# Expert-phase schedule rewritten around a two-room transposed-row buffer in PSUM, and the cross-attention pick table widened to 128 columns

A Trainium2 kernel in raw Bass, reviewed for correctness before it was run.

## The reference

~~~python
import numpy as np
import jax
import jax.numpy as jnp
def _softmax(x, axis=-1):
    return jax.nn.softmax(x, axis=axis)
def _gelu(x):
    return jax.nn.gelu(x, approximate=True)
def _silu(x):
    return jax.nn.silu(x)
def _sigmoid(x):
    return jax.nn.sigmoid(x)
def _layernorm(x, axis=-1, eps=1e-05):
    m = jnp.mean(x, axis=axis, keepdims=True)
    v = jnp.var(x, axis=axis, keepdims=True)
    return (x - m) / jnp.sqrt(v + eps)
def _scatter_add(tgt, idx, src, axis=0):
    return tgt.at[idx].add(src)
def _segment_sum(src, seg, n):
    return jax.ops.segment_sum(src, seg, n)
kernel_name = 'mk_decoder_postln_d1_seqx_r8_390068'
def setup_inputs(seed: int=0):
    np.random.seed(seed)
    _w = jnp.asarray
    def _rec_inputs():
        import jax
        import jax.numpy as jnp
        _rk = jax.random.key(seed)
        x = -0.0002928 + 1 * jax.random.normal(jax.random.fold_in(_rk, 1), (4, 256, 128), jnp.float32)
        _lenS = 256 - jax.random.randint(jax.random.fold_in(_rk, 7), (4,), 0, max(1, 256 // 4) + 1, jnp.int32)
        _lenS2 = 256 - jax.random.randint(jax.random.fold_in(_rk, 8), (4,), 0, max(1, 256 // 4) + 1, jnp.int32)
        _ctx_1024P = jax.random.normal(jax.random.fold_in(_rk, 11), (4, 16, 128), jnp.float32)
        _ctx_1024c = jax.random.dirichlet(jax.random.fold_in(_rk, 511), 0.3 * jnp.ones((16,), jnp.float32), (4, 256))
        _ctx_1024t = jnp.einsum('bsk,bkd->bsd', _ctx_1024c, _ctx_1024P)
        _ctx_1024t = _ctx_1024t * jax.lax.rsqrt(jnp.mean(jnp.square(_ctx_1024t)) + 1e-12) * 0.953939
        ctx_1024 = -1.39393e-06 + 0.999914 * (_ctx_1024t + 0.3 * jax.random.normal(jax.random.fold_in(_rk, 611), (4, 256, 128), jnp.float32))
        return (x, ctx_1024)
    x, ctx_1024 = _rec_inputs()
    def _L0_attn_setup():
        import jax, jax.numpy as jnp
        import numpy as np
        B, N, C, H = (2, 256, 128, 16)
        D = C // H
        EPS = 1e-12
        def l2norm(t):
            n = jnp.linalg.norm(t, axis=-1, keepdims=True)
            return t / jnp.maximum(n, EPS)
        key = jax.random.key(seed)
        k1, k2, k3 = jax.random.split(key, 3)
        x = jax.random.normal(k1, (B, N, C), dtype=jnp.float32)
        qkv_w = jax.random.normal(k2, (3 * C, C), dtype=jnp.float32) * (1.0 / np.sqrt(C))
        temperature = jnp.ones((H, 1, 1), dtype=jnp.float32)
        proj_w = jax.random.normal(k3, (C, C), dtype=jnp.float32) * (1.0 / np.sqrt(C))
        proj_b = jnp.zeros((C,), dtype=jnp.float32)
        return {'x': x, 'qkv_w': qkv_w, 'temperature': temperature, 'proj_w': proj_w, 'proj_b': proj_b}
    _L0_attn_all = _L0_attn_setup()
    _L0_attn_in = {k: v for k, v in _L0_attn_all.items() if k in ('qkv_w', 'temperature', 'proj_w', 'proj_b')}
    del _L0_attn_all
    def _L0_xattn_setup():
        import jax, jax.numpy as jnp
        import numpy as np
        import math
        D_MODEL = 128
        NUM_HEADS = 16
        MAX_LEN = 256
        D_HEAD = D_MODEL // NUM_HEADS
        BATCH = 2
        SEQ = 256
        def _skew(QEr):
            B, H, R, C = QEr.shape
            padded = jnp.pad(QEr, ((0, 0), (0, 0), (0, 0), (1, 0)))
            reshaped = padded.reshape(B, H, C + 1, R)
            return reshaped[:, :, 1:, :]
        root = jax.random.key(seed)
        ks = jax.random.split(root, 10)
        s = 1.0 / math.sqrt(D_MODEL)
        return {'query': jax.random.normal(ks[0], (BATCH, SEQ, D_MODEL), jnp.float32), 'key': jax.random.normal(ks[1], (BATCH, SEQ, D_MODEL), jnp.float32), 'value': jax.random.normal(ks[2], (BATCH, SEQ, D_MODEL), jnp.float32), 'Wq': jax.random.normal(ks[3], (D_MODEL, D_MODEL), jnp.float32) * s, 'bq': jax.random.normal(ks[4], (D_MODEL,), jnp.float32) * s, 'Wk': jax.random.normal(ks[5], (D_MODEL, D_MODEL), jnp.float32) * s, 'bk': jax.random.normal(ks[6], (D_MODEL,), jnp.float32) * s, 'Wv': jax.random.normal(ks[7], (D_MODEL, D_MODEL), jnp.float32) * s, 'bv': jax.random.normal(ks[8], (D_MODEL,), jnp.float32) * s, 'Er': jax.random.normal(ks[9], (MAX_LEN, D_HEAD), jnp.float32)}
    _L0_xattn_all = _L0_xattn_setup()
    _L0_xattn_in = {k: v for k, v in _L0_xattn_all.items() if k in ('Wq', 'bq', 'Wk', 'bk', 'Wv', 'bv', 'Er')}
    del _L0_xattn_all
    def _L0_ffn_setup():
        import jax, jax.numpy as jnp
        import numpy as np
        DIM = 128
        HIDDEN = 512
        E = 8
        B, S = (2, 512)
        key = jax.random.key(seed)
        ks = jax.random.split(key, 8)
        sd = 1.0 / np.sqrt(DIM)
        sh = 1.0 / np.sqrt(HIDDEN)
        return {'x': jax.random.normal(ks[0], (B, S, DIM), dtype=jnp.float32), 'router_w': jax.random.uniform(ks[1], (DIM, E), jnp.float32, -sd, sd), 'router_b': jax.random.uniform(ks[2], (E,), jnp.float32, -sd, sd), 'w1': jax.random.uniform(ks[3], (E, DIM, 2 * HIDDEN), jnp.float32, -sd, sd), 'b1': jax.random.uniform(ks[4], (E, 2 * HIDDEN), jnp.float32, -sd, sd), 'w2': jax.random.uniform(ks[5], (E, HIDDEN, DIM), jnp.float32, -sh, sh), 'b2': jax.random.uniform(ks[6], (E, DIM), jnp.float32, -sh, sh)}
    _L0_ffn_all = _L0_ffn_setup()
    _L0_ffn_in = {k: v for k, v in _L0_ffn_all.items() if k in ('router_w', 'router_b', 'w1', 'b1', 'w2', 'b2')}
    del _L0_ffn_all
    return {'x': x, 'ctx_1024': ctx_1024, 'L0_attn_qkv_w': _L0_attn_in['qkv_w'], 'L0_attn_temperature': _L0_attn_in['temperature'], 'L0_attn_proj_w': _L0_attn_in['proj_w'], 'L0_attn_proj_b': _L0_attn_in['proj_b'], 'L0_xattn_Wq': _L0_xattn_in['Wq'], 'L0_xattn_bq': _L0_xattn_in['bq'], 'L0_xattn_Wk': _L0_xattn_in['Wk'], 'L0_xattn_bk': _L0_xattn_in['bk'], 'L0_xattn_Wv': _L0_xattn_in['Wv'], 'L0_xattn_bv': _L0_xattn_in['bv'], 'L0_xattn_Er': _L0_xattn_in['Er'], 'L0_ffn_router_w': _L0_ffn_in['router_w'], 'L0_ffn_router_b': _L0_ffn_in['router_b'], 'L0_ffn_w1': _L0_ffn_in['w1'], 'L0_ffn_b1': _L0_ffn_in['b1'], 'L0_ffn_w2': _L0_ffn_in['w2'], 'L0_ffn_b2': _L0_ffn_in['b2']}
def reference(x, ctx_1024, L0_attn_qkv_w, L0_attn_temperature, L0_attn_proj_w, L0_attn_proj_b, L0_xattn_Wq, L0_xattn_bq, L0_xattn_Wk, L0_xattn_bk, L0_xattn_Wv, L0_xattn_bv, L0_xattn_Er, L0_ffn_router_w, L0_ffn_router_b, L0_ffn_w1, L0_ffn_b1, L0_ffn_w2, L0_ffn_b2):
    import jax
    import jax.numpy as jnp
    def _L0_attn_ref(x, qkv_w, temperature, proj_w, proj_b):
        import jax, jax.numpy as jnp
        import numpy as np
        B, N, C, H = (2, 256, 128, 16)
        D = C // H
        EPS = 1e-12
        def l2norm(t):
            n = jnp.linalg.norm(t, axis=-1, keepdims=True)
            return t / jnp.maximum(n, EPS)
        b, n, c = x.shape
        qkv = jnp.einsum('bnc,fc->bnf', x, qkv_w)
        q, k, v = jnp.split(qkv, 3, axis=-1)
        q = l2norm(q)
        k = l2norm(k)
        q = q.reshape(b, n, H, D).transpose(0, 2, 1, 3)
        k = k.reshape(b, n, H, D).transpose(0, 2, 1, 3)
        v = v.reshape(b, n, H, D).transpose(0, 2, 1, 3)
        scale = 1.0 / np.sqrt(D)
        q = q * scale
        k = k * scale
        attn = jnp.einsum('bhnd,bhkd->bhnk', q, k)
        attn = attn / temperature
        attn = jax.nn.softmax(attn, axis=-1)
        out = jnp.einsum('bhnk,bhkd->bhnd', attn, v)
        out = out.transpose(0, 2, 1, 3).reshape(b, n, c)
        out = jnp.einsum('bnc,oc->bno', out, proj_w) + proj_b
        return out
    def _L0_xattn_ref(query, key, value, Wq, bq, Wk, bk, Wv, bv, Er):
        import jax, jax.numpy as jnp
        import numpy as np
        import math
        D_MODEL = 128
        NUM_HEADS = 16
        MAX_LEN = 256
        D_HEAD = D_MODEL // NUM_HEADS
        BATCH = 2
        SEQ = 256
        def _skew(QEr):
            B, H, R, C = QEr.shape
            padded = jnp.pad(QEr, ((0, 0), (0, 0), (0, 0), (1, 0)))
            reshaped = padded.reshape(B, H, C + 1, R)
            return reshaped[:, :, 1:, :]
        B, S, D = query.shape
        H, dh = (NUM_HEADS, D_HEAD)
        q = (jnp.einsum('bsd,ed->bse', query, Wq) + bq).reshape(B, S, H, dh).transpose(0, 2, 1, 3)
        k = (jnp.einsum('bsd,ed->bse', key, Wk) + bk).reshape(B, S, H, dh).transpose(0, 2, 1, 3)
        v = (jnp.einsum('bsd,ed->bse', value, Wv) + bv).reshape(B, S, H, dh).transpose(0, 2, 1, 3)
        start = MAX_LEN - S
        Er_s = Er[start:, :]
        QEr = jnp.einsum('bhsd,ld->bhsl', q, Er_s)
        Srel = _skew(QEr)
        QK = jnp.einsum('bhsd,bhtd->bhst', q, k)
        attn = (QK + Srel) / math.sqrt(dh)
        causal = jnp.tril(jnp.ones((S, S), dtype=bool))
        attn = jnp.where(causal[None, None], attn, -jnp.inf)
        attn = jax.nn.softmax(attn, axis=-1)
        out = jnp.einsum('bhst,bhtd->bhsd', attn, v)
        out = out.transpose(0, 2, 1, 3).reshape(B, S, D)
        return out
    def _L0_ffn_ref(x, router_w, router_b, w1, b1, w2, b2):
        import jax, jax.numpy as jnp
        import numpy as np
        DIM = 128
        HIDDEN = 512
        E = 8
        B, S = (2, 512)
        logits = jnp.einsum('bsd,de->bse', x, router_w) + router_b
        probs = jax.nn.softmax(logits, axis=-1)
        top1 = jnp.argmax(probs, axis=-1)
        out = jnp.zeros_like(x)
        for i in range(E):
            h = jnp.einsum('bsd,df->bsf', x, w1[i]) + b1[i]
            a, g = jnp.split(h, 2, axis=-1)
            y = jnp.einsum('bsh,hd->bsd', a * jax.nn.sigmoid(g), w2[i]) + b2[i]
            out = out + jnp.where((top1 == i)[..., None], y, 0.0)
        return out
    x = _layernorm(x + _L0_attn_ref(x, L0_attn_qkv_w, L0_attn_temperature, L0_attn_proj_w, L0_attn_proj_b), axis=-1)
    x = _layernorm(x + _L0_xattn_ref(x, ctx_1024, ctx_1024, L0_xattn_Wq, L0_xattn_bq, L0_xattn_Wk, L0_xattn_bk, L0_xattn_Wv, L0_xattn_bv, L0_xattn_Er), axis=-1)
    x = _layernorm(x + _L0_ffn_ref(x, L0_ffn_router_w, L0_ffn_router_b, L0_ffn_w1, L0_ffn_b1, L0_ffn_w2, L0_ffn_b2), axis=-1)
    return x
_drawn_inputs = setup_inputs
def setup_inputs(seed=0):
    import zlib
    import numpy as np
    out = dict(_drawn_inputs(seed))
    spreads = {'L0_attn_temperature': (1.0, 0.6), 'L0_attn_proj_b': (0.0, 0.1)}
    factors = {'L0_xattn_bk': 8.0, 'L0_ffn_b1': 3.694}
    for name, (base, spread) in spreads.items():
        noise = np.random.default_rng([zlib.crc32(name.encode()), seed]).standard_normal(out[name].shape)
        drawn = base * np.exp(spread * noise) if base else spread * noise
        out[name] = jnp.asarray(drawn.astype(out[name].dtype))
    for name, factor in factors.items():
        out[name] = (out[name] * factor).astype(out[name].dtype)
    return out
~~~

## The kernel before

This version passed the check below.

Parts that the change does not touch are left out, as marked.

~~~python
from contextlib import ExitStack
import concourse.bass as bass
from concourse import mybir
FP32 = mybir.dt.float32
BF16 = mybir.dt.bfloat16
I32 = mybir.dt.int32
U32 = mybir.dt.uint32
ALU = mybir.AluOpType
ACT = mybir.ActivationFunctionType
AX = mybir.AxisListType
NB, NT, C = 4, 256, 128
H, D = 16, 8
P = 128
TT = NT // P
NTK = NB * TT
HEADS_A_GROUP = 4
NG = H // HEADS_A_GROUP
VW = 32
NTERM = 6
SR = NTERM * D
QB = 32
NQB = NT // QB
OTHERS = slice(NT // 2, NT)
E, F = 8, 512
SLOTS = P
NTILE = NB * TT + E - 1
LN_EPS = 1e-5
MASKED = -1e30
ROW = C + 1
REGION = NB * NT
NMORE = NTILE - E
PARKED = NMORE + 1
OUTS = 4
BLANK_PIECES, BLANK_ROWS = 4, 9
WARMING = {"nm1": 15, "x2T": 2, "lg": 6, "rk": 4}
AT_ONCE = 2
AT_START = (5, 1, 14)
def steps_of(text):
    return tuple((stage, step, int(batch)) for stage, step, batch in (x.split(".") for x in text.split()))
ORDER = steps_of("""
# ... lines 41 to 73 left out
A_FILLS = {"A1.qkv": ("qkv0", "qkv1"), "A1.qkT": ("qkT",), "A2.pv1": ("pv0",), "A2.nm0": ("norm0",), "A2.k2T": ("k2T",),
           "A2.pv3": ("pv1",), "A2.nm1": ("norm1",), "A2.oT": ("oT",), "A2.proj": ("proj",), "A2.x1T": ("x1T",),
           "A2.q2T": ("q2T",), "A1.shT0": ("shiftT0",), "A1.shT1": ("shiftT1",)}
B_FILLS = {"B.v": ("v",), **{f"B.tr{q}": (f"tr{q}",) for q in range(NQB)}, "B.pv0": ("pv0",), "B.pv1": ("pv1",),
# ... lines 78 to 80 left out
IN_A = {use: n + 1 for n, use in enumerate(fills(A_FILLS))}
IN_B = {use: n + 1 for n, use in enumerate(fills(B_FILLS))}
SCORES = [(name, b, int(step[len(name):])) for stage, step, b in ORDER for name in (step.rstrip("0123456789"),)
          if (stage, name) in (("A1", "d"), ("A2", "st"))]
TURN = {use: n for n, use in enumerate(SCORES)}
# ... lines 86 to 97 left out
PACED_BY = {("A1", "qsin"): ("qs_in", 64, 0, 0), ("A1", "d"): ("sa_full", 16, 1, 1), ("A1", "shT0"): ("m_in0", 16, 0, 16),
            ("A1", "shT1"): ("m_in1", 16, 0, 16), ("A2", "st"): ("st_full", 16, 1, 1), ("A2", "q2T"): ("qz_in", 32, 0, 32),
            ("B", "sc"): ("sc_full", NQB, 1, 1)}
PACE = pace_points()
# ... lines 102 to 111 left out
def build(nc, x_rows, x_cols, ctx_cols, wqkv_t, temperature, wproj_t, proj_b, wq_t, bq, wk_t, bk, wv_t, bv,
          er_t, router_w, router_b, w1, b1_cols, w2, b2, out):
    ctx = ExitStack()
    with ctx:
        def one(ap):
            return ap.squeeze(0)
        def sb(name, shape, dt=FP32):
            return ctx.enter_context(nc.sbuf_tensor(name, shape, dt))
        def pb(name, shape, dt=FP32):
            return ctx.enter_context(nc.psum_tensor(name, shape, dt))
        def sem(name):
            return ctx.enter_context(nc.semaphore(name))
        def dram(name, shape, dt=FP32):
            return nc.dram_tensor(name, shape, dt, kind="Internal").ap()
# ... lines 126 to 154 left out
        EW = 400
# ... lines 156 to 197 left out
        Z = sb("Z", [P, H, NT], BF16)
        QZ = sb("QZ", [P, H, NT], BF16)
        KZ = sb("KZ", [P, H, NT], BF16)
# ... lines 201 to 216 left out
        rs2 = sb("rs2", [P, TT])
        x2 = sb("x2", [P, TT, ROW])
        x2T = sb("x2T", [P, NT])
        logits = sb("logits", [P, TT, E])
# ... lines 221 to 228 left out
        oh = sb("oh", [P, TT, E])
        ohb = sb("ohb", [P, TT, E], BF16)
        cnt = sb("cnt", [P, E])
        start = sb("start", [P, E])
        gt = sb("gt", [P, E, NTK - 1])
        sums = [sb(f"sums{k}", [P, E // 2 + E]) for k in range(4)]
        nti, ends = sums[0][:, E // 2:], sums[3][:, E // 2:]
        skip = sb("skip", [P, E])
        pos = sb("pos", [P, TT, E])
        mine = sb("mine", [P, TT, E])
        slotf = sb("slotf", [P, TT])
        slot = sb("slot", [P, TT], I32)
        le = sb("le", [P, NMORE, E])
        skips = sb("skips", [P, NMORE, E])
        tef = sb("tef", [P, NMORE])
        tef7 = sb("tef7", [P, NMORE])
        tile_e = sb("tile_e", [P, NMORE], I32)
        skipped = sb("skipped", [P, NMORE])
        tile_row = sb("tile_row", [P, NMORE], I32)
        QZr = QZ[:, :, :].rearrange("p h t -> p (h t)").bitcast(FP32)
        KZr = KZ[:, :, :].rearrange("p h t -> p (h t)").bitcast(FP32)
        def rooms(tile, spec):
            at, got = 0, []
            for n_, width in spec:
                got.append(tile[:, at:at + n_ * width].rearrange("p (n w) -> p n w", w=width))
                at += n_ * width
            return got
        blank = w1_sb[:, 3:5, :].rearrange("p e t -> p (e t)")[:, 0:BLANK_ROWS * ROW].rearrange("p (r c) -> p r c", c=ROW)
        flatP1 = P1[:, :, :, :, :].rearrange("p g k h q -> p (g k h q)")
        flatP2b = P2b[:, :, :, :].rearrange("p k h q -> p (k h q)")
        PICKS = 3 * H * SR
        picks = flatP2b[:, 0:PICKS].bitcast(BF16)
        pick_q, pick_k = (picks[:, i * PICKS:(i + 1) * PICKS].rearrange("p (w j m) -> p w j m", w=3, m=2 * SR) for i in range(2))
        WIDE = 2 * 64 - 2 * D
        wide_picks = w1_sb[:, 5:8, :].rearrange("p e t -> p (e t)").bitcast(BF16)[:, 0:3 * H * WIDE]
        pick_both = wide_picks.rearrange("p (w h m) -> p w h m", w=3, h=H)
        Q_BLOCKS = ((0, 0, 3, 1), (1, 3, 6, 2), (2, 4, 5, 1))
        K_BLOCKS = ((0, 2, 5, 1), (1, 0, 6, 5), (2, 1, 2, 1))
        def picked_blocks(table, part, g, first, past, step):
            blocks = table[:, part, :, g * SR:(g + 1) * SR].rearrange("p j (k d) -> p j k d", d=D)[:, :, first:past:step, :]
            of_heads = identb[:, :].rearrange("p (d g j) -> p g j d", g=2, d=D)[:, g, :, :]
            return blocks, of_heads.unsqueeze(2).broadcast_to(blocks.shape)
        odd_rows = sb("odd_rows", [P, 1])
        def as_fp32(tile):
            return tile[:, :, :].rearrange("p h t -> p (h t)").bitcast(FP32)
        wide, narrow = 2 * F, F // P * C
        more_w1 = [as_fp32(QS0)[:, 0:wide], as_fp32(QS0)[:, wide:2 * wide], as_fp32(KS0)[:, 0:wide], more_room[:, :]] \
            + [flatP2b[:, i * wide:(i + 1) * wide] for i in range(3)]
        more_w2 = [room.rearrange("p (k c) -> p k c", c=C) for room in
                   [as_fp32(QZ)[:, i * narrow:(i + 1) * narrow] for i in range(4)]
                   + [flatP2b[:, 3 * wide + i * narrow:3 * wide + (i + 1) * narrow] for i in range(2)] + [as_fp32(Z)[:, 2 * narrow:3 * narrow]]]
        more_b2 = as_fp32(KS2)[:, wide:wide + NMORE * C].rearrange("p (d c) -> p d c", c=C)
        xg, = rooms(KZr, ((NTILE, ROW),))
        act_, xgT, y, res3, early_rows, slot_no, at_slot = rooms(flatP1, ((2, F), (2, P), (OUTS, C), (2, C), (AT_ONCE, ROW), (AT_ONCE, P), (AT_ONCE * TT, P)))
        sg, = rooms(P2a[:, :, :].rearrange("p h q -> p (h q)"), ((2, F),))
        bias_cols = sb("bias_cols", [P, E, 2 * F // P])
        more_cols = sb("more_cols", [P, NMORE, 2 * F // P])
        b2_row = sb("b2_row", [P, E, C])
        xb2 = sb("xb2", [P, 2, C])
        hot = sb("hot", [P, NMORE, E])
        picked = KS2[:, :, :].rearrange("p h t -> p (h t)").bitcast(FP32)[:, 0:NMORE * 2 * F // P * E].rearrange("p (d k e) -> p d k e", k=2 * F // P, e=E)
        st3 = sb("st3", [P, 2, 6])
        mv3 = sb("mv3", [P, 2, 2])
        ve3 = sb("ve3", [P, 2])
        rs3 = sb("rs3", [P, 2])
        token = sb("token", [P, NTILE], I32)
        SA = pb("SA", [P, 2, 512])
        MA = pb("MA", [P, 512])
        SB = pb("SB", [P, 4, 512])
        MB = pb("MB", [P, 512])
        MAb = MA[:, :].bitcast(BF16)
        MBb = MB[:, :].bitcast(BF16)
        UP = ([SA[:, 0, :], SA[:, 1, :]], [SB[:, 0, :], SB[:, 1, :]])
        s = {n: sem(n) for n in (
# ... lines 303 to 309 left out
            "oh_ok", "slot_ok", "row_known", "te_ok", "scat", "bias_in", "more_cols_ok", "more_in0", "more_in1", "more_in2", "more_in3", "more_in4", "more_in5", "more_in6", "xb2_ok",
            "early_in", "slot_no_ok", "at_slot_ok", "xg_in0", "xg_in1", "xg_in2", "xg_in3", "xgT_full", "xgT_ok", "gate_full", "up_full", "sg_ok", "act_ok", "down_full", "res3_ok", "st3_ok", "mv3_ok",
            "ve3_ok", "rs3_ok", "x3_ok", "o_out0", "o_out1", "o_out2", "o_out3",
        )}
# ... lines 314 to 319 left out
        def turns(steps):
            for stage, step, b in ORDER:
                name, index = step.rstrip("0123456789"), step[len(step.rstrip("0123456789")):]
                if (stage, name) in steps:
                    steps[stage, name](b, *([int(index)] if index else []))
        def tile_steps(*work):
            for turn in range(-1, NTILE + 2):
                for offset, f in work:
                    if 0 <= turn + offset < NTILE:
                        f(turn + offset, (turn + offset) % 2)
        XG_GROUPS = (("xg_in0", 0, 1), ("xg_in1", 1, 3), ("xg_in2", 3, E), ("xg_in3", E, NTILE))
# ... lines 331 to 336 left out
        def _(sp):
# ... lines 338 to 355 left out
            Q_ROWS = (((0, 3, 0),), ((5, 1, 1),), ((3, 2, 1),))
            K_ROWS = (((2, 3, 0),), ((5, 1, 1),), ((0, 2, 1),))
# ... lines 358 to 453 left out
            for room in range(OUTS):
                sp.wait_ge(s[f"o_out{room}"], 16 * len(range(room, NTILE, OUTS)))
        @block.gpsimd
        def _(pool):
# ... lines 458 to 467 left out
            pool.wait_ge(s["ident_ok"], 1)
            g.tensor_copy(identb[:, :], ident[:, :]).then_inc(s["consts"], 1)
            link(g.memset(QS0[:, :, :].rearrange("p h t -> p (h t)").bitcast(U32), 0))
            link(g.memset(KS0[:, :, :].rearrange("p h t -> p (h t)").bitcast(U32), 0))
# ... lines 472 to 510 left out
            def late_constants(b):
# ... lines 512 to 519 left out
                link(g.iota(iota_t[:, :], pattern=[[1, NMORE]], base=0, channel_multiplier=0, allow_small_or_imprecise_dtypes=True))
                g.iota(iota_c[:, :], pattern=[[SLOTS, NTK - 1]], base=SLOTS, channel_multiplier=0, allow_small_or_imprecise_dtypes=True).then_inc(s["consts"], 1)
            def words(tile):
                return tile[:, :, :].rearrange("p h t -> p (h t)").bitcast(U32)
# ... lines 524 to 560 left out
            def scatter_rows(b):
                if b == NB - 1:
                    pool.wait_ge(s["early_in"], 16 * AT_ONCE)
                pool.wait_ge(s["slot_ok"], b + 1)
                for i in range(TT):
                    pool.indirect_dma_start(out=sorted_x, out_offset=bass.IndirectOffsetOnAxis(ap=slot[:, i:i + 1], axis=0),
                                            in_=x2[:, i, :], in_offset=None).then_inc(s["scat"], 16)
            turns({
                ("A1", "qkT"): late_constants, ("A1", "k"): constants,
# ... lines 570 to 574 left out
            })
            def root3(j, par):
                pool.wait_ge(s["ve3_ok"], j + 1)
                g.tensor_tensor(out=rs3[:, par:par + 1], in0=ve3[:, par:par + 1], in1=half[:, 0:1], op=ALU.pow).then_inc(s["rs3_ok"], 1)
            def rows_home(j, par):
                pool.wait_ge(s["x3_ok"], j + 1)
                pool.indirect_dma_start(out=out.rearrange("b t c -> (b t) c"),
# ... lines 582 to 586 left out
        def _(act):
            a = nc.scalar
            def copy(dst, src):
                return a.activation(dst, src, ACT.Copy)
            def a_out(b, use, dst, src):
                wait(act, "ma_full", a_full(b, use))
                copy(dst, src).then_inc(s["ma_free"], 1)
            def b_out(b, use, dst, src):
                wait(act, "mb_full", b_full(b, use))
                copy(dst, src).then_inc(s["mb_free"], 1)
            def qkv_out(b):
                wait(act, "qkn_ok", b)
                wait(act, "v1_ok", b)
                for i in range(TT):
                    a_out(b, f"qkv{i}", qkv[:, i, :], MA[:, 0:3 * C])
                    act.wait_ge(s["ma_free"], a_full(b, f"qkv{i}"))
                    for k in range(2):
# ... lines 604 to 606 left out
            def qkT_out(b):
                wait(act, "spa_ok", 3 * b)
                a_out(b, "qkT", qkT[:, :, :], MA[:, :].rearrange("p (w t) -> p w t", w=2))
            def stacked(b, hp):
                if hp == 0:
                    act.wait_ge(s["stack0_fill"], 1)
                    act.wait_ge(s["odd_ok"], 1)
                act.wait_ge(s["ex_full"], hp + 1)
                room = SB[:, hp % 4, :]
                copy(QS0[0:SR, column_a(0, hp), :], room[0:SR, 0:NT])
                a.activation(QS0[0:2 * SR, column_a(1, hp), :], room[0:2 * SR, 0:NT], ACT.Copy, scale=odd_rows[0:2 * SR, :])
                copy(KS0[0:2 * SR, hp, :], room[0:2 * SR, NT:2 * NT]).then_inc(s["ex_out"], 1)
            def values(b):
                if b == 0:
# ... lines 621 to 634 left out
            def weighed1(b, grp):
                if grp % 2:
                    a_out(b, f"pv{grp // 2}", OT1[:, :], MA[:, :])
            def first_heads(b, n):
                if n == 0:
                    act.wait_ge(s["sc_full"], (b - 1) * NQB)
                act.wait_ge(s["gt_full0"], n + 1)
                to, room = Zs[b % 2][:, 0:H // 2, 64 * n:64 * n + 64], SA[:, 0, :].rearrange("p (h q) -> p h q", q=64)
                copy(to[0:SR, :, 0:64:2], room[0:SR, :, 0:64:2])
                copy(to[64:64 + SR, :, 1:64:2], room[64:64 + SR, :, 1:64:2]).then_inc(s["first_ok"], 1)
            def rough(qb):
                return Sm if qb in (2, 3) else Sb
            def copy_scores(b, qb):
                act.wait_ge(s["sc_full"], b * NQB + qb + 1)
                if qb in (4, 5):
                    act.wait_ge(s["mb_full"], b_full(b, f"tr{qb - 4}"))
                if qb >= 6:
                    wait(act, "maxed", b * 4 + qb - 5)
                if qb < 2:
                    wait(act, "maxed", b * 4 + qb - 1)
                if qb in (2, 3) and b > 0:
                    wait(act, "mb_full", b_full(b - 1, f"tr{qb + 4}"))
                copy(rough(qb)[:, qb % 2, :], SB[:, banks_b(qb)[0], :]).then_inc(s["copied"], 1)
            def exp2(b, qb):
                act.wait_ge(s["shifted"], b * NQB + qb + 1)
                qs, at = slice(QB * (qb % 4), QB * (qb % 4) + QB), banks_b(qb)[0]
                if qb < 4:
                    a.activation(P2a[:, :, qs], SB[:, at, :].rearrange("p (h q) -> p h q", h=H), ACT.Exp)\
                        .then_inc(s["exp2"], 1)
                else:
                    a.activation(P2b[:, :, :, qs].rearrange("p k h q -> p (k h) q"),
                                 SB[:, at:at + 2, :].rearrange("p k (h q) -> p (k h) q", h=H), ACT.Exp).then_inc(s["exp2"], 1)
            def cross_query_rows(b, k):
                if k == 1:
                    act.wait_ge(s["pattern_ok"], 1)
                    copy(Z[:, :, :].rearrange("p h t -> p (h t)").bitcast(FP32), two_ones[:, :].broadcast_to([P, H * NT // 2])).then_inc(s["z_fill"], 1)
            act.wait_ge(s["picks_clear"], 1)
            act.wait_ge(s["consts"], 1)
            for part, begin, past, step in Q_BLOCKS:
                for g in range(2):
                    blocks, of_heads = picked_blocks(pick_q, part, g, begin, past, step)
                    ins = copy(blocks, of_heads)
            ins.then_inc(s["pick_q_ok"], 1)
            turns({
                ("A1", "qkv"): qkv_out, ("A1", "qkT"): qkT_out, ("A1", "ex"): stacked, ("A1", "vcp"): values, ("A1", "shT"): shifts, ("A1", "k"): cross_query_rows,
                ("A2", "st"): exp1, ("A2", "pv"): weighed1,
                ("A2", "oT"): lambda b: a_out(b, "oT", O1T[:, :], MA[:, 0:NT]),
                ("A2", "x1T"): lambda b: a_out(b, "x1T", x1T[:, :], MA[:, 0:NT]),
                ("B", "gt"): first_heads, ("B", "sc"): copy_scores, ("B", "sh"): exp2,
                ("B", "pv"): lambda b, qt: b_out(b, f"pv{qt}", OT2[:, :], MB[:, :]),
                ("B", "x2T"): lambda b: b_out(b, "x2T", x2T[:, :], MB[:, 0:NT]),
            })
            a.activation(early[:, :], early[:, :], ACT.Sigmoid)
            def column(j, k):
                return bias_cols[:, j, k:k + 1] if j < E else more_cols[:, j - E, k:k + 1]
            def rows_out(j, par):
                wait(act, "up_full", j - 1)
                act.wait_ge(s["xgT_full"], j + 1)
                copy(xgT[:, par, :], MA[:, 0:P]).then_inc(s["xgT_ok"], 1)
            def gate(j, par):
                if j == 0:
                    wait(act, "bias_in", 32)
                if j == E:
                    wait(act, "more_cols_ok", 1)
                wait(act, "act_ok", j - 1)
                act.wait_ge(s["gate_full"], j + 1)
                for k in range(F // P):
                    q = slice(k * P, (k + 1) * P)
                    a.activation(sg[:, par, q], UP[par][1][:, q], ACT.Sigmoid, bias=column(j, F // P + k))\
                        .then_inc(s["sg_ok"], 1)
            tile_steps((1, rows_out), (0, gate))
        @block.vector
        def _(dve):
            v = nc.vector
            n = [0]
            def link(ins):
                ins.then_inc(s["dchain"], 1)
                n[0] += 1
                dve.wait_ge(s["dchain"], n[0])
            def part_ok(ins, name, number):
                ins.then_inc(s[name], 1)
                wait(dve, name, number)
            def words(tile):
                return tile[:, :, :].rearrange("p h t -> p (h t)").bitcast(U32)
            TWO_ONES = 0x3F803F80
            v.memset(early[:, :], 0.0).then_inc(s["fill"], 1)
            v.memset(two_ones[:, :].bitcast(U32), TWO_ONES).then_inc(s["pattern_ok"], 1)
            v.memset(picks.bitcast(U32), 0).then_inc(s["picks_clear"], 1)
            dve.wait_ge(s["picks_clear"], 1)
            dve.wait_ge(s["consts"], 1)
            for part, begin, past, step in K_BLOCKS:
                for g in range(2):
                    blocks, of_heads = picked_blocks(pick_k, part, g, begin, past, step)
                    ins = v.tensor_copy(blocks, of_heads)
            ins.then_inc(s["pick_k_ok"], 1)
            dve.wait_ge(s["temp_in"], 16)
            link(v.reciprocal(temp[:, :], temp[:, :]))
            link(v.tensor_scalar(trow[:, :, :], temp[:, :].unsqueeze(1).broadcast_to([P, D, H]), 1.0 / D, None, ALU.mult))
            def value_ones(values_, name):
                link(v.memset(values_[:, :, :, :], 0.0))
                v.memset(values_[:, :, :, D:D + 1], 1.0).then_inc(s[name], 1)
            def split_er():
                link(v.memset(ErS[:, :].bitcast(U32), 0))
                link(v.memset(er_mask[:, :], MASKED))
# ... lines 739 to 802 left out
            def maxima(b, u):
                hp, qt = divmod(u, 2)
                dve.wait_ge(s["sa_full"], b * 16 + u + 1)
                v.tensor_reduce(out=negm1[:, hp // 4, qt, :, hp % 4], in_=SA[:, bank_a("d", b, u), :].rearrange("p (g k) -> p g k", g=2),
                                axis=AX.X, op=ALU.max, negate=True).then_inc(s["negm1_ok"], 1)
            def norm1(b, pair):
                dve.wait_ge(s["ma_full"], a_full(b, f"norm{pair}"))
# ... lines 810 to 819 left out
            def keys2(b):
                if b == 0:
                    dve.wait_ge(s["c_in"], 16 * 5)
                dve.wait_ge(s["ma_full"], a_full(b, "k2T"))
                v.tensor_scalar(qk2T[:, 1, :], MA[:, 0:NT], bk_col[:, :], None, ALU.add).then_inc(s["ma_free"], 1)
                dve.wait_ge(s["ma_free"], a_full(b, "k2T"))
                wait(dve, "pk_out", b * 48)
# ... lines 827 to 844 left out
            def last_heads(b, n):
# ... lines 846 to 849 left out
                v.tensor_copy(to[0:SR, :, 0:64:2], room[0:SR, :, 0:64:2])
                v.tensor_copy(to[64:64 + SR, :, 1:64:2], room[64:64 + SR, :, 1:64:2]).then_inc(s["last_ok"], 1)
            def first_queries(b):
                dve.wait_ge(s["qz_in"], b * 32 + 32)
# ... lines 854 to 858 left out
            def max_tiles(b, qb):
                if qb >= 4:
                    dve.wait_ge(s["copied"], b * NQB + qb + 1)
                    dve.wait_ge(s["mb_full"], b_full(b, f"tr{qb - 2}"))
                    v.tensor_tensor(out=Sm[:, qb % 2, :], in0=SB[:, 2 * (qb % 2) + 1, :], in1=Sb[:, qb % 2, :],
                                    op=ALU.max).then_inc(s["maxed"], 1)
            def maxima2(b, qb):
                dve.wait_ge(s["mb_full"], b_full(b, f"tr{qb}"))
                v.tensor_reduce(out=negm2[:, qb, :], in_=MBb[:, 0:512].rearrange("p (c k) -> p c k", c=4), axis=AX.X,
                                op=ALU.max, negate=True).then_inc(s["mb_free"], 1)
            def norm2(b, qt):
                dve.wait_ge(s["mb_full"], b_full(b, f"norm{qt}"))
# ... lines 871 to 880 left out
            TE = [P, TT, E]
# ... lines 882 to 933 left out
            def column(j, k):
                return bias_cols[:, j, k:k + 1] if j < E else more_cols[:, j - E, k:k + 1]
            def glu(j, par):
                wait(dve, "down_full", j - 1)
                dve.wait_ge(s["up_full"], j + 1)
# ... lines 939 to 943 left out
                ins.then_inc(s["act_ok"], 1)
            def residual3(j, par):
                wait(dve, "x3_ok", j - 1)
                wait_rows(dve, j)
# ... lines 948 to 952 left out
                dve.wait_ge(s["down_full"], j + 1)
                v.tensor_tensor(out=res3[:, par, :], in0=SB[:, 2 + par, 0:C], in1=xb2[:, par, :], op=ALU.add).then_inc(s["res3_ok"], 1)
                dve.wait_ge(s["res3_ok"], j + 1)
                v.bn_stats(st3[:, par, :], res3[:, par, :]).then_inc(s["st3_ok"], 1)
                dve.wait_ge(s["st3_ok"], j + 1)
                v.memset(pad[:, :], 0.0)
                v.bn_aggr(mv3[:, par, :], st3[:, par, :]).then_inc(s["mv3_ok"], 1)
                dve.wait_ge(s["mv3_ok"], j + 1)
                v.tensor_scalar(ve3[:, par:par + 1], mv3[:, par, 1:2], LN_EPS, None, ALU.add).then_inc(s["ve3_ok"], 1)
            def norm3(j, par):
                wait(dve, f"o_out{j % OUTS}", 16 * (j // OUTS))
                dve.wait_ge(s["rs3_ok"], j + 1)
# ... lines 965 to 972 left out
        def _(pe):
            mm = nc.tensor.matmul
            def tr(dst, src, idn):
                return nc.tensor.transpose(dst, src, idn)
            def a_box(b, use):
# ... lines 978 to 983 left out
            def project_x(b):
# ... lines 985 to 988 left out
                for i in range(TT):
                    a_box(b, f"qkv{i}")
                    mm(MA[:, 0:3 * C], xT[:, i * P:(i + 1) * P], wqkv[:, :], start=True, stop=True).then_inc(s["ma_full"], 1)
                    if b == 0:
                        stay_busy(AT_START[i + 1])
# ... lines 994 to 1030 left out
            def transpose_shifts(b, a):
                pe.wait_ge(s["negm1_ok"], b * 16 + 8 * a + 8)
                a_box(b, f"shiftT{a}")
                tr(MAb[0:TT * H // 2, 0:P], negm1[:, a, :, :, :].rearrange("p q g j -> p (q g j)"), identb[:, :]).then_inc(s["ma_full"], 1)
            def scores_t(b, u):
                hp, kt = divmod(u, 2)
                if u % 8 == 0:
                    pe.wait_ge(s[f"m_in{u // 8}"], b * 16 + 16)
                bank = score_bank("st", b, u)
                mm(SA[:, bank, :], KSs[b % 2][:, hp, kt * P:(kt + 1) * P], QSs[b % 2][:, column_a(0, hp):column_a(1, hp) + 1:4, :], start=True, stop=True).then_inc(s["st_full"], 1)
            def weigh1(b, grp):
                if grp == 0:
# ... lines 1043 to 1076 left out
            def project_q2(b):
                a_box(b, "q2T")
                mm(MA[:, 0:NT], wq[:, :], x1T[:, :], start=True, stop=True).then_inc(s["ma_full"], 1)
            def project_k2(b):
                pe.wait_ge(s["cT_in"], b * 16 + 16)
                a_box(b, "k2T")
                mm(MA[:, 0:NT], wk[:, :], cT[:, :], start=True, stop=True).then_inc(s["ma_full"], 1)
            def project_v2(b):
                b_box(b, "v")
# ... lines 1086 to 1104 left out
            def scores2(b, qb):
# ... lines 1106 to 1117 left out
                for kt in range(1 if qb < 4 else 2):
# ... lines 1119 to 1122 left out
                    for q in range(0, QB, 2):
                        w = NT - 1 - (QB * qb + q) + kt * P
                        last = mm(bank[:, :, q:q + 2], ErS[:, w:w + P], queries[:, :, QB * qb + q:QB * qb + q + 2],
                                  start=False, stop=False, skip_group_check=True)
                last.then_inc(s["sc_full"], 1)
            def transpose_scores(b, qb):
# ... lines 1129 to 1132 left out
                src = Sb if qb < 2 else Sm
                b_box(b, f"tr{qb}")
                for c in range(4):
                    last = tr(MBb[:, c * P:(c + 1) * P], src[:, qb % 2, c * P:(c + 1) * P], identb[:, :])
                last.then_inc(s["mb_full"], 1)
            def shift(b, qb):
                pe.wait_ge(s["mb_free"], b_full(b, f"tr{qb}") + 1)
                for kt in range(1 if qb < 4 else 2):
                    for c in range(4):
                        last = mm(SB[:, banks_b(qb)[kt], c * P:(c + 1) * P], negm2[:, qb, c:c + 1].broadcast_to([P, P]),
                                  identb[:, :], start=False, stop=True, skip_group_check=True)
                last.then_inc(s["shifted"], 1)
            def weigh2(b, qt):
                wait(pe, "exp2", b * NQB + 4 * qt + 4)
                b_box(b, f"pv{qt}")
                for grp in range(NG):
                    for kt in range(qt + 1):
                        for i in range(HEADS_A_GROUP):
                            h = grp * HEADS_A_GROUP + i
                            rhs = P2a[:, h, :] if qt == 0 else P2b[:, kt, h, :]
                            last = mm(MB[VW * i:VW * i + VW, grp * P:(grp + 1) * P], V2[:, kt, h, :], rhs,
                                      start=(kt == 0), stop=(kt == qt))
                last.then_inc(s["mb_full"], 1)
            def transpose_o2(b, qt):
                b_box(b, f"norm{qt}")
                for grp in range(NG):
                    last = tr(MB[:, grp * P:(grp + 1) * P], OT2[:, grp * P:(grp + 1) * P], ident[:, :])
                last.then_inc(s["mb_full"], 1)
            def x2_to_cols(b):
                pe.wait_ge(s["x2_ok"], b + 1)
                b_box(b, "x2T")
                for i in range(TT):
                    last = tr(MB[:, i * P:(i + 1) * P], x2[:, i, 0:C], ident[:, :])
                last.then_inc(s["mb_full"], 1)
            def router(b):
                b_box(b, "logits")
                for i in range(TT):
                    last = mm(MB[:, i * E:(i + 1) * E], x2T[:, i * P:(i + 1) * P], wr[:, :], start=True, stop=True)
                last.then_inc(s["mb_full"], 1)
            pe.wait_ge(s["ident_ok"], 1)
            pe.wait_ge(s["consts"], 1)
            def rank(b):
                pe.wait_ge(s["oh_ok"], b + 1)
                b_box(b, "ranks")
                mm(MB[:, 0:TT * E], before[:, :], ohb[:, :, :].rearrange("p t e -> p (t e)"), start=True, stop=False, skip_group_check=True)
                mm(MB[:, E:2 * E], ones_b[:, :], ohb[:, 0, :], start=False, stop=False, skip_group_check=True)
                for i in range(TT):
                    last = mm(MB[:, TT * E:(TT + 1) * E], ones_b[:, :], ohb[:, i, :], start=False, stop=(i == TT - 1), skip_group_check=True)
                last.then_inc(s["mb_full"], 1)
            def cross_constants(b):
# ... lines 1183 to 1186 left out
                if b == 0:
                    pe.wait_ge(s["w_in"], 16 * 5)
                    pe.wait_ge(s["fill"], 1)
                    pe.wait_ge(s["stack0_fill"], 1)
            def keep_busy(b, step):
                if b == NB - 1:
                    pe.wait_ge(s["ma_free"], len(IN_A))
                    for _ in range(WARMING[step]):
                        mm(MA[:, :], identb[:, :], Z[:, 0:2, :].rearrange("p h t -> p (h t)"), start=True, stop=True)
            def norm_then(b, qt):
                transpose_o2(b, qt)
                if qt == 1:
                    keep_busy(b, "nm1")
            def x2_then(b):
                x2_to_cols(b)
                keep_busy(b, "x2T")
            def router_then(b):
                router(b)
                keep_busy(b, "lg")
            def rank_then(b):
                rank(b)
                keep_busy(b, "rk")
            turns({
                ("A1", "qkv"): project_x, ("A1", "qkT"): transpose_q_k, ("A1", "ex"): stack_heads, ("A1", "d"): scores1, ("A1", "shT"): transpose_shifts,
                ("A1", "vcp"): first_weights, ("A2", "q2T"): project_q2,
                ("A2", "st"): scores_t, ("A2", "pv"): weigh1, ("A2", "nm"): transpose_o, ("A2", "oT"): o_to_cols,
                ("A2", "proj"): project_o, ("A2", "x1T"): x1_to_cols, ("A2", "k2T"): project_k2,
                ("B", "v"): project_v2, ("B", "gt"): stack_queries, ("B", "sc"): scores2, ("B", "tr"): transpose_scores, ("B", "sh"): shift,
                ("B", "pv"): weigh2, ("B", "nm"): norm_then, ("B", "x2T"): x2_then, ("B", "lg"): router_then,
                ("B", "rk"): rank_then,
            })
            pe.wait_ge(s["bigw"], 16 * 2 * E)
            def rows_to_cols(j, par):
                wait(pe, "xgT_ok", j)
                if j >= AT_ONCE:
                    wait_rows(pe, j)
                    tr(MA[:, 0:P], xg[:, j, 0:C], ident[:, :]).then_inc(s["xgT_full"], 1)
                    return
                pe.wait_ge(s["early_in"], 16 * AT_ONCE)
                pe.wait_ge(s["at_slot_ok"], j + 1)
                mm(MA[:, 0:P], early_rows[:, j, 0:C], ident[:, :], start=True, stop=False)
                for i in range(TT):
                    last = mm(MA[:, 0:P], x2[:, i, 0:C], at_slot[:, TT * j + i, :], start=False, stop=(i == TT - 1))
                last.then_inc(s["xgT_full"], 1)
            def up(j, par):
                if j >= E:
                    pe.wait_ge(s[f"more_in{j - E}"], 48)
                wait(pe, "act_ok", j - 1)
                pe.wait_ge(s["xgT_ok"], j + 1)
                weights = w1_sb[:, j, :] if j < E else more_w1[j - E]
                for bank, first, full in ((1, F, "gate_full"), (0, 0, "up_full")):
                    for k in range(F // P):
                        at = first + k * P
                        last = mm(UP[par][bank][:, k * P:(k + 1) * P], weights[:, at:at + P], xgT[:, par, :], start=True, stop=True)
                    last.then_inc(s[full], 1)
            def down(j, par):
                wait(pe, "res3_ok", j - 1)
                pe.wait_ge(s["act_ok"], j + 1)
                weights = w2_sb[:, j, :, :] if j < E else more_w2[j - E]
                for k in range(F // P):
                    last = mm(SB[:, 2 + par, 0:C], act_[:, par, k * P:(k + 1) * P], weights[:, k, :],
                              start=(k == 0), stop=(k == F // P - 1))
                last.then_inc(s["down_full"], 1)
            tile_steps((0, up), (1, rows_to_cols), (-1, down))
def kernel(**inputs):
    import numpy as np
    import concourse.bacc as bacc
    from concourse.bass_utils import run_bass_kernel_spmd as run
    def cols(a):
        return np.asarray(a).transpose(0, 2, 1)
    def by_part(w):
        w = np.asarray(w)
        return w.reshape((H, D) + w.shape[1:]).swapaxes(0, 1).reshape(w.shape)
    def even_odd_heads(w):
        w = np.asarray(w)
        return w.reshape((H // 2, 2, -1) + w.shape[1:]).swapaxes(0, 1).reshape(w.shape)
    i = {k: np.asarray(v) for k, v in inputs.items()}
    wq1, wk1, wv1 = np.split(i["L0_attn_qkv_w"], 3)
    arrays = {
        "x_rows": i["x"].reshape(NB, TT, P, C).transpose(0, 2, 1, 3),
        "x_cols": cols(i["x"]),
        "ctx_cols": cols(i["ctx_1024"]),
        "wqkv_t": np.concatenate([even_odd_heads(wq1), even_odd_heads(wk1), wv1]).T,
        "temperature": even_odd_heads(i["L0_attn_temperature"].reshape(H)),
        "wproj_t": i["L0_attn_proj_w"].T,
        "proj_b": i["L0_attn_proj_b"],
        "wq_t": by_part(i["L0_xattn_Wq"]).T,
        "bq": by_part(i["L0_xattn_bq"]),
        "wk_t": by_part(i["L0_xattn_Wk"]).T,
        "bk": by_part(i["L0_xattn_bk"]),
        "wv_t": i["L0_xattn_Wv"].T,
        "bv": i["L0_xattn_bv"],
        "er_t": i["L0_xattn_Er"].T,
        "router_w": i["L0_ffn_router_w"],
        "router_b": i["L0_ffn_router_b"],
        "w1": i["L0_ffn_w1"],
        "b1_cols": i["L0_ffn_b1"].reshape(E, 2 * F // P, P).transpose(2, 0, 1),
# ... lines 1284 to 1286 left out
    arrays = {k: np.ascontiguousarray(v) for k, v in arrays.items()}
    nc = bacc.Bacc("TRN2", target_bir_lowering=False, num_devices=1)
    args = [nc.dram_tensor("in_" + k, a.shape, FP32, kind="ExternalInput").ap() for k, a in arrays.items()]
    out = nc.dram_tensor("out", (NB, NT, C), FP32, kind="ExternalOutput").ap()
# ... lines 1291 to 1294 left out
~~~

## The change

The change lets the tensor engine bring the rows of a second expert tile into column form before the scalar engine has copied out the first. `MA` is split into two rooms of `P` columns chosen by tile parity, and the tensor engine's wait on `xgT_ok` is relaxed by one. The step lists of the tensor and scalar engines are written out by hand, so both early tiles are prepared first and later tiles run up, next rows, down. `WIDE` becomes `P`, so each stationary operand taken from `pick_both` spans all 128 columns.

~~~diff
--- before.py
+++ after.py
@@ -258,9 +258,9 @@
         flatP2b = P2b[:, :, :, :].rearrange("p k h q -> p (k h q)")
         PICKS = 3 * H * SR
         picks = flatP2b[:, 0:PICKS].bitcast(BF16)
         pick_q, pick_k = (picks[:, i * PICKS:(i + 1) * PICKS].rearrange("p (w j m) -> p w j m", w=3, m=2 * SR) for i in range(2))
-        WIDE = 2 * 64 - 2 * D
+        WIDE = P
         wide_picks = w1_sb[:, 5:8, :].rearrange("p e t -> p (e t)").bitcast(BF16)[:, 0:3 * H * WIDE]
         pick_both = wide_picks.rearrange("p (w h m) -> p w h m", w=3, h=H)
         Q_BLOCKS = ((0, 0, 3, 1), (1, 3, 6, 2), (2, 4, 5, 1))
         K_BLOCKS = ((0, 2, 5, 1), (1, 0, 6, 5), (2, 1, 2, 1))
@@ -689,9 +689,9 @@
                 return bias_cols[:, j, k:k + 1] if j < E else more_cols[:, j - E, k:k + 1]
             def rows_out(j, par):
                 wait(act, "up_full", j - 1)
                 act.wait_ge(s["xgT_full"], j + 1)
-                copy(xgT[:, par, :], MA[:, 0:P]).then_inc(s["xgT_ok"], 1)
+                copy(xgT[:, par, :], MA[:, par * P:(par + 1) * P]).then_inc(s["xgT_ok"], 1)
             def gate(j, par):
                 if j == 0:
                     wait(act, "bias_in", 32)
                 if j == E:
@@ -701,9 +701,16 @@
                 for k in range(F // P):
                     q = slice(k * P, (k + 1) * P)
                     a.activation(sg[:, par, q], UP[par][1][:, q], ACT.Sigmoid, bias=column(j, F // P + k))\
                         .then_inc(s["sg_ok"], 1)
-            tile_steps((1, rows_out), (0, gate))
+            for j in range(AT_ONCE):
+                rows_out(j, j % 2)
+            for j in range(NTILE):
+                gate(j, j % 2)
+                if AT_ONCE <= j + 2 < NTILE + 1 and j == 0:
+                    rows_out(2, 0)
+                elif j >= 2 and j + 1 < NTILE:
+                    rows_out(j + 1, (j + 1) % 2)
         @block.vector
         def _(dve):
             v = nc.vector
             n = [0]
@@ -1216,18 +1223,19 @@
                 ("B", "rk"): rank_then,
             })
             pe.wait_ge(s["bigw"], 16 * 2 * E)
             def rows_to_cols(j, par):
-                wait(pe, "xgT_ok", j)
+                wait(pe, "xgT_ok", j - 1)
+                room = MA[:, par * P:(par + 1) * P]
                 if j >= AT_ONCE:
                     wait_rows(pe, j)
-                    tr(MA[:, 0:P], xg[:, j, 0:C], ident[:, :]).then_inc(s["xgT_full"], 1)
+                    tr(room, xg[:, j, 0:C], ident[:, :]).then_inc(s["xgT_full"], 1)
                     return
                 pe.wait_ge(s["early_in"], 16 * AT_ONCE)
                 pe.wait_ge(s["at_slot_ok"], j + 1)
-                mm(MA[:, 0:P], early_rows[:, j, 0:C], ident[:, :], start=True, stop=False)
+                mm(room, early_rows[:, j, 0:C], ident[:, :], start=True, stop=False, skip_group_check=True)
                 for i in range(TT):
-                    last = mm(MA[:, 0:P], x2[:, i, 0:C], at_slot[:, TT * j + i, :], start=False, stop=(i == TT - 1))
+                    last = mm(room, x2[:, i, 0:C], at_slot[:, TT * j + i, :], start=False, stop=(i == TT - 1), skip_group_check=True)
                 last.then_inc(s["xgT_full"], 1)
             def up(j, par):
                 if j >= E:
                     pe.wait_ge(s[f"more_in{j - E}"], 48)
@@ -1246,9 +1254,21 @@
                 for k in range(F // P):
                     last = mm(SB[:, 2 + par, 0:C], act_[:, par, k * P:(k + 1) * P], weights[:, k, :],
                               start=(k == 0), stop=(k == F // P - 1))
                 last.then_inc(s["down_full"], 1)
-            tile_steps((0, up), (1, rows_to_cols), (-1, down))
+            for j in range(AT_ONCE):
+                rows_to_cols(j, j % 2)
+            for j in range(AT_ONCE):
+                up(j, j % 2)
+            down(0, 0)
+            for j in range(AT_ONCE, NTILE):
+                if j == AT_ONCE:
+                    rows_to_cols(j, j % 2)
+                up(j, j % 2)
+                if j + 1 < NTILE:
+                    rows_to_cols(j + 1, (j + 1) % 2)
+                down(j - 1, (j - 1) % 2)
+            down(NTILE - 1, (NTILE - 1) % 2)
 def kernel(**inputs):
     import numpy as np
     import concourse.bacc as bacc
     from concourse.bass_utils import run_bass_kernel_spmd as run
~~~

## The check

The check is the build for the chip, then a run in the instruction-level simulator with its race detector on. The run must end, and the outputs must be finite and agree with the reference within bounds. The ways it can end:

A. it passes
B. a data race: two accesses to the same memory (SBUF, PSUM or DRAM) that nothing orders, a PSUM bank conflict among them
C. a semaphore race: a wait that different increments can meet, or an increment or clear that is not ordered with a wait and can change what the wait sees
D. deadlock or hang: instructions wait on each other for ever, whether the build finds the cycle, the simulator stops, or the run times out
E. NaN or inf turns up in an output or on the way
F. wrong values: finite, but they differ from the reference by more than the check allows
G. a read of memory that was never written or still holds another tile's data, or an access out of bounds
H. the build refuses the kernel: no space, an operand or instruction that the hardware rules do not allow, or a check of the builder such as low-precision accumulation
I. the chip stops the program with an error

## The review, before the run

**MA, the two rooms.** This is the riskiest part. `MA = pb("MA", [P, 512])` in FP32 is 2 KiB per partition, exactly one PSUM bank. The rooms `MA[:, 0:128]` and `MA[:, 128:256]` are therefore disjoint in bytes but share a bank on all four quadrants.

The old `wait(pe, "xgT_ok", j)` held row step j until every earlier copy had left the bank. The new wait is `j - 1`:
- `rows_to_cols(0)` waits on no copy. Its last matmul raises `xgT_full` to 1.
- `rows_to_cols(1)` waits for `xgT_ok` >= 0, which is no wait. Its other waits, `early_in` and `at_slot_ok` >= 2, say nothing about ScalarE.
- `rows_out(0)` starts at `xgT_full` >= 1 and reads `MA[:, 0:128]`.

Three fp32 matmuls into `MA[:, 128:256]` thus follow directly on TensorE while ScalarE reads the other half. Nothing orders the pair. The Trainium skill's PSUM page says two engines on one bank and quadrant collide even at disjoint columns, and that the hardware does not arbitrate. `skip_group_check=True` concerns accumulation groups and orders nothing.

The rest of the kernel keeps engines that work at the same time in separate banks. `UP` puts gate and up in different banks. `down` spends a bank per parity, `SB[:, 2 + par, 0:C]`, on 128 columns.

**Later trips of MA.** `rows_to_cols(2)` follows `up(1)`, which waited for `xgT_ok` >= 2. For j >= 3, `rows_to_cols(j)` follows `up(j-1)`, which waited for `xgT_ok` >= j. All earlier copies are then finished, so the only exposed pair is `rows_to_cols(1)` against `rows_out(0)`. Reuse of the same half is safe: step j+2 needs `xgT_ok` >= j+1.

**xgT in SBUF.** `rows_out(j)` waits for `up_full` >= j-1, so `up(j-2)` has finished reading that parity. Safe.

**Coverage of steps.** NTILE is 8 + 7 = 15.
- ScalarE runs rows_out 0, 1, gate 0, rows_out 2, gate 1, gate 2, rows_out 3, and so on to gate 13, rows_out 14, gate 14. Each step runs once, in order.
- TensorE runs rows 0, 1, up 0, 1, down 0, rows 2, up 2, rows 3, down 1, up 3, rows 4, down 2, and ends with down 14. Each step runs once.

**Deadlock.**
- `down(0)` needs `act_ok` 1, which needs gate 0; that comes before `rows_out(2)` on ScalarE.
- `rows_out(2)` needs `xgT_full` 3, given by `rows_to_cols(2)` right after `down(0)`.
- `down(1)` needs gate 1, behind `rows_out(2)` only.
- Gate 2 needs `up(2)`, which needs `xgT_ok` 3, already given.
- `up(3)` needs `rows_out(3)`, behind gate 2.

The relative order of up and down is as before, so the unchanged vector program should still advance. No cycle found.

**sg, act_, UP and down banks.** Their waits on `act_ok`, `down_full` and `res3_ok` are unchanged and still match the order. Each semaphore touched has one producing engine, so no wait can be met by a different increment.

**Accumulation.** The first group's last matmul is issued before the second group's `start=True` clears the bank's bits. No open partial sum is lost. Each transpose writes its own room.

**WIDE.** The table needs 3 * 16 * 128 = 6144 bf16, and `w1_sb[:, 5:8, :]` offers 3 * 1024 fp32, or 6144 bf16. It fits exactly. Output rows 112 to 127 are extra, and the visible copies read only `0:SR` and `64:64 + SR`. The omitted clear must cover all 128 columns, and the omitted matmul's output must have as many rows as its stationary operand has columns; a hard-coded 112 in that output alone would fail the build. The load of expert 7 must already wait for these matmuls.

**Numerics.** The arithmetic and dtypes are unchanged.

The least trust goes to the missing order between `rows_to_cols(1)` and `rows_out(0)` in the bank of `MA`. A pass requires the detector to compare bytes only and ignore banks.

A 0.20, B 0.68, C 0.02, D 0.03, E 0.01, F 0.02, G 0.01, H 0.02, I 0.01

Forecast: B

## The result

The version failed with a data race.

~~~text
PsumBankConflict: PSUM bank conflict (core 0): Activation READ(MA) and the earlier PE WRITE(MA) both use PSUM bank 2, partitions 0-31, and nothing orders them: the earlier instruction is PE instruction #2733 and engine Activation is only synchronized with PE instructions through #2730. Two engines may not access one 2048-byte PSUM bank within the same 32-partition quadrant at the same time, reads included and whether or not their bytes overlap (here partitions 0-127 on PE and 0-127 on Activation): the bank is one single-ported RAM per partition and the hardware does not arbitrate. On trn2 the NEFF runs to completion and NRT reports TRAINIUM_NC_ERROR_TYPE_PSUM_COLLISION (NRT_EXEC_COMPLETED_WITH_ERR, code 1004), a colliding read can return corrupted data and a colliding Activation or DVE write is mostly dropped; measured for every pairing of a PE write, an Activation read or write and a DVE read or write in one block, clean across quadrants and across banks. Order the two with a semaphore wait, or put them on different banks. (neuron-cc's scheduler fences such pairs, in a pass concourse does not run; Tile serializes the accesses to each PSUM bank.)
Prior Instruction I-5852 :  PE Matmult out=[dt.float32@MA_set+128:[[512, 128], [1, 128]]] in=[dt.float32@P1_set+2946:[[4096, 128], [1, 128]], dt.float32@x2_set+129:[[258, 128], [1, 128]]] start_tensor_calc=False stop_tensor_calc=True tile_size=(128, 128) tile_position=(0, 0)  update:S[xgT_full]++1
Current Instruction I-1316 : ACT Activation wait:S[xgT_full]>=1 out=[dt.float32@P1_set+1024:[[4096, 128], [1, 128]]] in=[dt.float32@MA_set:[[512, 128], [1, 128]], 0, 1, 0] func=ActivationFunctionType.Copy  update:S[xgT_ok]++1
~~~

## The repair

A later version passed the same check. Against the failing version:

~~~diff
--- before.py
+++ after.py
@@ -684,19 +684,19 @@
                 ("B", "pv"): lambda b, qt: b_out(b, f"pv{qt}", OT2[:, :], MB[:, :]),
                 ("B", "x2T"): lambda b: b_out(b, "x2T", x2T[:, :], MB[:, 0:NT]),
             })
             a.activation(early[:, :], early[:, :], ACT.Sigmoid)
             def column(j, k):
                 return bias_cols[:, j, k:k + 1] if j < E else more_cols[:, j - E, k:k + 1]
             def rows_out(j, par):
                 wait(act, "up_full", j - 1)
                 act.wait_ge(s["xgT_full"], j + 1)
-                copy(xgT[:, par, :], MA[:, par * P:(par + 1) * P]).then_inc(s["xgT_ok"], 1)
+                copy(xgT[:, par, :], (MA, MB)[par][:, 0:P]).then_inc(s["xgT_ok"], 1)
             def gate(j, par):
                 if j == 0:
                     wait(act, "bias_in", 32)
                 if j == E:
                     wait(act, "more_cols_ok", 1)
                 wait(act, "act_ok", j - 1)
                 act.wait_ge(s["gate_full"], j + 1)
                 for k in range(F // P):
                     q = slice(k * P, (k + 1) * P)
@@ -1219,25 +1219,27 @@
                 ("A2", "st"): scores_t, ("A2", "pv"): weigh1, ("A2", "nm"): transpose_o, ("A2", "oT"): o_to_cols,
                 ("A2", "proj"): project_o, ("A2", "x1T"): x1_to_cols, ("A2", "k2T"): project_k2,
                 ("B", "v"): project_v2, ("B", "gt"): stack_queries, ("B", "sc"): scores2, ("B", "tr"): transpose_scores, ("B", "sh"): shift,
                 ("B", "pv"): weigh2, ("B", "nm"): norm_then, ("B", "x2T"): x2_then, ("B", "lg"): router_then,
                 ("B", "rk"): rank_then,
             })
             pe.wait_ge(s["bigw"], 16 * 2 * E)
             def rows_to_cols(j, par):
                 wait(pe, "xgT_ok", j - 1)
-                room = MA[:, par * P:(par + 1) * P]
+                room = (MA, MB)[par][:, 0:P]
                 if j >= AT_ONCE:
                     wait_rows(pe, j)
                     tr(room, xg[:, j, 0:C], ident[:, :]).then_inc(s["xgT_full"], 1)
                     return
                 pe.wait_ge(s["early_in"], 16 * AT_ONCE)
                 pe.wait_ge(s["at_slot_ok"], j + 1)
+                if j == 1:
+                    pe.wait_ge(s["mb_free"], 1 + len(IN_B))
                 mm(room, early_rows[:, j, 0:C], ident[:, :], start=True, stop=False, skip_group_check=True)
                 for i in range(TT):
                     last = mm(room, x2[:, i, 0:C], at_slot[:, TT * j + i, :], start=False, stop=(i == TT - 1), skip_group_check=True)
                 last.then_inc(s["xgT_full"], 1)
             def up(j, par):
                 if j >= E:
                     pe.wait_ge(s[f"more_in{j - E}"], 48)
                 wait(pe, "act_ok", j - 1)
                 pe.wait_ge(s["xgT_ok"], j + 1)
~~~

## Which parts matter

Each of these was run through the same check:

- only the part of the repair at lines 693 to 693 (from `copy(xgT[:, par, :], MA[:, par * P:(par + 1) * P]).then_inc(s["xgT_ok"`) of the failing version: failed with a data race, as before
- only the part of the repair at lines 1228 to 1228 (from `room = MA[:, par * P:(par + 1) * P]`) of the failing version: failed with a data race ("PsumBankConflict: PSUM bank conflict (core 0): PE WRITE(MB) and the earlier DVE READ(MB) both use PSUM bank 7, partitions 0-31, and nothing orders them: the earlier instruction is DVE instruction #394 and engine PE is only synchronized with DVE instructions through #393. Two engines may not access one 2048-byte PSUM bank within the same 32-partition quadrant at the same time, reads included and whether or not their bytes overlap (here partitions 0-127 on DVE and 0-127 on PE): the bank is one single-ported RAM per partition and the hardware does not arbit")
- only the part of the repair at lines 1235 to 1235 (from `mm(room, early_rows[:, j, 0:C], ident[:, :], start=True, stop=False, s`) of the failing version: failed with a data race, as before
- the repair without its part at lines 693 to 693 (from `copy(xgT[:, par, :], MA[:, par * P:(par + 1) * P]).then_inc(s["xgT_ok"`) of the failing version: gave wrong values ("output 0 (4, 256, 128): relative error 1.300e-01 (under 2e-2 is asked for); farthest at (3, 124, 28): -0.38472840189933777 for -1.1691803932189941")
- the repair without its part at lines 1228 to 1228 (from `room = MA[:, par * P:(par + 1) * P]`) of the failing version: failed with a data race, as before
- the repair without its part at lines 1235 to 1235 (from `mm(room, early_rows[:, j, 0:C], ident[:, :], start=True, stop=False, s`) of the failing version: failed with a data race ("PsumBankConflict: PSUM bank conflict (core 0): PE WRITE(MB) and the earlier DVE READ(MB) both use PSUM bank 7, partitions 0-31, and nothing orders them: the earlier instruction is DVE instruction #394 and engine PE is only synchronized with DVE instructions through #393. Two engines may not access one 2048-byte PSUM bank within the same 32-partition quadrant at the same time, reads included and whether or not their bytes overlap (here partitions 0-127 on DVE and 0-127 on PE): the bank is one single-ported RAM per partition and the hardware does not arbit")

## Why

**The fault.** Three parts of the change act together. `room = MA[:, par * P:(par + 1) * P]` puts the two parities in two halves of one tensor. `MA = pb("MA", [P, 512])` is FP32, so it is 2048 bytes per partition, one PSUM bank. `wait(pe, "xgT_ok", j - 1)` then no longer holds row step j until the copy of step j-1 is done. The hand-written TensorE list issues `rows_to_cols(1)` right after `rows_to_cols(0)`; in the old list `up(0)`, which waits for `xgT_ok` >= 1, stood between them. The old `wait(pe, "xgT_ok", j)` kept ScalarE's reads and TensorE's writes of that bank apart in time.

**The pair in the message.** The Activation waits on `xgT_full>=1` and writes `P1_set+1024`. In `flatP1`, `act_` takes 2 * 512 = 1024 elements, so 1024 is `xgT` of parity 0: this is `rows_out(0)`. The Matmult writes `MA_set+128` and reads `P1_set+2946`. `at_slot` begins at 1024 + 256 + 512 + 256 + 258 + 256 = 2562, and 2562 + 3 * 128 = 2946 is entry 3 = `TT * 1 + 1`. So it is the last matmul of `rows_to_cols(1)`.

The order of events:
- The last matmul of `rows_to_cols(0)` raises `xgT_full` to 1, which releases `rows_out(0)`.
- In `rows_to_cols(1)`, the `xgT_ok` target is 0. `early_in` and `at_slot_ok` do not involve this copy. Its three matmuls follow with no wait on ScalarE.
- ScalarE is known to be behind PE only through #2730, while the conflicting write is #2733. The gap of three fits those three matmuls.

The halves do not overlap, but the bank and quadrants are the same, and that is what the tool compares.

**The repair.** It has three parts, and the runs show that all are needed.
- Line 1228, `room = (MA, MB)[par][:, 0:P]`, removes the reported conflict by moving odd steps to another bank. Without it the race stays as before.
- Line 693 makes ScalarE read the same place. Without it the values are wrong (relative error 1.300e-01), because the odd copies still read `MA[:, 128:256]`. Alone it leaves the race.
- The inserted `pe.wait_ge(s["mb_free"], 1 + len(IN_B))` for `j == 1` holds the expert phase's first write of `MB` behind an earlier VectorE read. Without it the tool reports PE WRITE(MB) against DVE READ(MB) on bank 7. Alone it leaves the first race.

This is a cure. With two banks, step j reuses the bank of step j-2, and `xgT_ok` >= j-1 says exactly that this bank has been read. The overlap the change wanted is kept.

`WIDE = P`, the hand-written step lists and `skip_group_check=True` stay in the repaired version, which passes. The step lists place the two row steps back to back, but they need no edit once the banks differ.

Going back to `wait(pe, "xgT_ok", j)` on the single bank should also order the pair at the cost of the overlap; not run.

**Not settled.** The counting of `mb_free` lies partly in lines left out, so `1 + len(IN_B)` cannot be derived here; the passing run shows only that it suffices. Which step issues DVE #394 is not settled either.

## On a chip

It can do harm on a chip when the copy and the matmuls overlap in time. The Trainium skill's PSUM page says that a TensorE write and a ScalarE read on one bank and quadrant, even at disjoint columns, raise an error at the end of the run, and that the colliding read mostly returns wrong data; the tool message names the same error and says that a colliding read can return corrupted data. No chip run of this kernel is shown.

## The review in hindsight

The review was right in both letter and place. The deciding step was to size `MA` ("exactly one PSUM bank") and then put numbers into the relaxed wait: "`rows_to_cols(1)` waits for `xgT_ok` >= 0, which is no wait." It named `rows_to_cols(1)` against `rows_out(0)`, and the operand offsets in the message decode to exactly that pair.

Its clearing of the later trips agrees with the code: `up(j-1)` waits for `xgT_ok` >= j before row step j is issued. Its findings of no deadlock and a fitting `WIDE` agree with the repaired version, which keeps both and passes. The remaining doubt was whether the detector compares bytes only; the message answers it with "whether or not their bytes overlap".

## What to carry to other kernels

When one PSUM tile is split into two rooms for double buffering, count bytes against the 2 KiB bank: column halves of one bank are not two buffers for two different engines. When a wait is relaxed by one, put the first trips' numbers in and see which pair has lost its order. When a buffer moves to another bank, move the reader with the writer and check that the first write is ordered behind the earlier accesses of that bank by every other engine. The partial runs here failed when any one of the repair's three parts was missing.
